# A change to a kernel

A Trainium2 kernel in raw Bass. Each change is traced through the code before it is run; then its result is given, and at the end why.

## The inputs

From the reference program:

~~~python
kernel_name = 'mk_adaln_d2_jaxref_r8_5ba522'
~~~

The reference program's inputs, by name, type and shape:

~~~text
L0_attn_x: float32 [2, 1024, 128]
L0_attn_w_qkv: float32 [384, 128]
L0_attn_b_qkv: float32 [384]
L0_attn_w_lepe: float32 [128, 1, 3]
L0_attn_b_lepe: float32 [128]
L0_ffn_wqkv: float32 [2, 128, 1536]
L0_ffn_q_scale: float32 [2, 64]
L0_ffn_k_scale: float32 [2, 64]
L0_ffn_wo: float32 [2, 512, 128]
L0_ffn_ln_g: float32 [2, 128]
L0_ffn_ln_b: float32 [2, 128]
L0_ffn_w1: float32 [2, 128, 682]
L0_ffn_b1: float32 [2, 682]
L0_ffn_w2: float32 [2, 341, 128]
L0_ffn_b2: float32 [2, 128]
L0_c: float32 [2, 128]
L0_wmod: float32 [128, 768]
L1_attn_Wq: float32 [128, 128]
L1_attn_bq: float32 [128]
L1_attn_Wk: float32 [128, 128]
L1_attn_bk: float32 [128]
L1_attn_Wv: float32 [128, 128]
L1_attn_bv: float32 [128]
L1_attn_gamma: float32 [128]
L1_attn_beta: float32 [128]
L1_ffn_Wg: float32 [4, 128, 4]
L1_ffn_bg: float32 [4, 4]
L1_ffn_W1: float32 [4, 128, 512]
L1_ffn_b1: float32 [4, 512]
L1_ffn_W2: float32 [4, 512, 128]
L1_ffn_b2: float32 [4, 128]
L1_c: float32 [2, 128]
L1_wmod: float32 [128, 768]
~~~

## The kernel

This version passes the check below. Parts that the changes do not touch are left out, as marked.

~~~python
from contextlib import ExitStack, contextmanager
import numpy as np
import concourse.bass as bass
import concourse.mybir as mybir
F32 = mybir.dt.float32
BF16 = mybir.dt.bfloat16
F32R = mybir.dt.float32r
ALU = mybir.AluOpType
ACT = mybir.ActivationFunctionType
AX = mybir.AxisListType
P = 128
BATCH, SEQ, DIM = 2, 1024, 128
TOK = BATCH * SEQ
CHUNK = 512
CHUNKS = TOK // CHUNK
TILES = TOK // P
SEQ_TILES = SEQ // P
EPS = 1e-5
HEADS, HEAD_DIM = 16, 8
# ... lines 20 to 26 stand in the diff
INNER = W_HEADS * W_DIM
PAIRS = W_HEADS // 2
QK_SCALE = 8.0
KEYS = P + WINDOW
MASKED = -1e37
# ... lines 32 to 36 left out
def low_part(dve, dst, src, high):
    return dve.tensor_tensor(dst, src, high.bitcast(F32), ALU.subtract)
# ... lines 39 to 42 left out
def shape_constants():
    f = np.float32
    c = {}
# ... lines 46 to 52 stand in the diff
    pair[W_DIM:, W_DIM:] = 1
    c["head_ones"] = pair
    select = np.zeros((P, EXPERTS, P), f)
    for e in range(EXPERTS):
        select[e:3 * EXPERTS:EXPERTS, e, :] = 1
    c["moe_select"] = select
    half = np.arange(0, HEAD_DIM, 2, dtype=f)
# ... lines 60 to 66 stand in the diff
    inv = (f(1.0) / f(10000.0) ** (half / f(W_DIM))).astype(f)
    t = np.arange(SEQ, dtype=f)
    freqs = t[:, None] * inv[None, :]
    base = ((half + f(0.4 * W_DIM)) / f(1.4 * W_DIM)).astype(f)
    power = (t - SEQ // 2) / f(WINDOW // 2)
# ... lines 72 to 80 left out
    first = np.where(j < WINDOW, f(MASKED), band).astype(f)
# ... lines 82 to 86 left out
def sems(nc, *names):
    return [nc.alloc_semaphore(n) for n in names]
@contextmanager
def scope(nc):
    before = nc.snapshot_sems()
    yield
    nc.clear_and_free_semaphores(nc.allocated_since(before))
    nc.all_engine_barrier()
@contextmanager
def rearmed(nc, *names):
    with scope(nc):
# ... lines 98 to 112 stand in the diff
        def _(sp):
            sp.dma_start(k.c[:, :], A["c"]).then_inc(c_in, 16)
            for l in range(2):
# ... lines 116 to 122 stand in the diff
            act.wait_ge(c_in, 16)
            act.activation(e[:, :], k.c[:, :], ACT.Exp, scale=-1.0).then_inc(exps, 1)
        @block.tensor
        def _(pe):
            pe.wait_ge(w_in, 32)
            pe.wait_ge(silu, 1)
            for l in range(2):
                for m in range(PARTS):
                    last = pe.matmul(ps[:, l, m, :], w[:, l, m * DIM:(m + 1) * DIM],
                                     s[:, l * BATCH:(l + 1) * BATCH], start=True, stop=True)
            last.then_inc(mods, 1)
        @block.vector
        def _(dve):
            n = [0]
            def link(ins):
                n[0] += 1
                ins.then_inc(chain, 1)
                dve.wait_ge(chain, n[0])
# ... lines 141 to 156 left out
def layer_norm(nc, k, tag, src, dst, scale, shift, residual=None, names=sems):
    mean, centred, squared, var, rooted, inverse, spread, scaled, shifted = names(nc, *(f"{tag}_{n}" for n in LN_SEMS))
    ctx = ExitStack()
    with ctx:
# ... lines 161 to 164 left out
        at = [slice(c * CHUNK, (c + 1) * CHUNK) for c in range(CHUNKS)]
# ... lines 166 to 168 left out
        block = ctx.enter_context(nc.Block())
# ... lines 170 to 215 left out
        def _(dve):
# ... lines 217 to 235 left out
            if residual:
                x, gate = residual
                for c in range(CHUNKS):
# ... lines 239 to 266 stand in the diff
    with ctx:
        def sb(name, shape, dt=F32):
            return ctx.enter_context(nc.sbuf_tensor(f"{tag}_{name}", shape, dt))
# ... lines 270 to 276 stand in the diff
            cos, sin = sb("cos", [P, SEQ]), sb("sin", [P, SEQ])
        else:
            same = sb("same", [P, TOK])
            vraw = sb("vraw", [P, TOK])
# ... lines 281 to 283 left out
        (tables_in,) = sems(nc, f"{tag}_tables_loaded")
# ... lines 285 to 288 left out
        def of(t, s):
            return t[:, s % 2, cols[s // 2]]
        block = ctx.enter_context(nc.Block())
        @block.sync
        def _(sp):
            for dst, src in loads:
                sp.dma_start(dst, src).then_inc(w_in, 16)
# ... lines 296 to 307 stand in the diff
            sp.wait_ge(stored, 16 * n)
        @block.tensor
        def _(pe):
            pe.wait_ge(w_in, 16 * len(loads))
            def project(s):
                if s >= 2:
                    pe.wait_ge(drained if rotary else operand, s - 1)
                pe.matmul(bank[s % 2], w[:, (s % 2) * DIM:(s % 2 + 1) * DIM], h[:, cols[s // 2]],
                          start=True, stop=True).then_inc(projected, 1)
            def swap_pairs(s):
# ... lines 318 to 320 left out
                if s >= 2:
                    pe.wait_ge(swap_drained, s - 1)
                pe.matmul(bank[2 + s % 2], swap[:, :], val[:, s, :], start=True, stop=True).then_inc(swapped, 1)
            def project_v(c):
                if c >= 2:
                    pe.wait_ge(v_done, c - 1)
# ... lines 327 to 346 left out
        def _(act):
            for dst, src in tables:
                act.dma_start(dst, src).then_inc(tables_in, 16)
            act.wait_ge(w_in, 16 * len(loads))
# ... lines 351 to 353 left out
            def biased(s):
                act.wait_ge(projected, s + 1)
                act.activation(val[:, s, :], bank[s % 2], ACT.Identity, bias=bias[:, s % 2:s % 2 + 1])\
                   .then_inc(operand, 1)
# ... lines 358 to 366 stand in the diff
                               bias=bias[:, 2:3]).then_inc(v_done, 1)
            def v_tok(c):
                act.wait_ge(v_turned, c + 1)
                b, t0 = c // 2, c % 2 * 4
# ... lines 371 to 385 stand in the diff
        def _(dve):
            dve.wait_ge(w_in, 16 * len(loads))
            def ramps(s):
# ... lines 389 to 391 left out
                dve.tensor_scalar(val[:, s, :], bank[s % 2], b, 0.0, ALU.add, ALU.max).then_inc(drained, 1)
            def times_cos(s):
                dve.wait_ge(feature, s + 1)
                if s == 0:
                    dve.wait_ge(tables_in, 16 * len(tables))
                dve.tensor_tensor(tmp[:, s, :], val[:, s, :], cos[:, pos(s)], ALU.mult).then_inc(cosined, 1)
            def times_sin(s):
# ... lines 399 to 407 stand in the diff
                if rotary and 1 <= s < NU + 1:
                    times_cos(s - 1)
# ... lines 410 to 416 stand in the diff
                    dve.tensor_tensor(same[:, cols[c]], vraw[:, cols[c]], vraw[:, cols[c]], ALU.is_equal)\
                       .then_inc(sined, 1)
                    dve.memset(k.v_ch[:, cols[c]], 0.0).then_inc(sined, 1)
                    dve.wait_ge(sined, 2 * c + 2)
                    dve.copy_predicated(k.v_ch[:, cols[c]], same[:, cols[c]].bitcast(mybir.dt.uint32),
                                        vraw[:, cols[c]]).then_inc(v_clean, 1)
        @block.gpsimd
        def _(pool):
            def feature_sum(s):
                pool.wait_ge(exped, s + 1)
                pool.wait_ge(drained, s + 1)
                pool.tensor_tensor(val[:, s, :], val[:, s, :], tmp[:, s, :], ALU.add).then_inc(feature, 1)
# ... lines 429 to 458 stand in the diff
        def sb(name, shape, dt=F32):
            return ctx.enter_context(nc.sbuf_tensor(f"{tag}_{name}", shape, dt))
        q_op, k_op, loaded = operands.q, operands.k, operands.loaded
# ... lines 462 to 470 stand in the diff
            stage_vo = [sb(f"v0_{r}", [P, SEQ_TILES, GROUP, 32]) for r in range(RING)]
            only_ones = sb("only_ones", [P, 32])
            diag = sb("diag", [P, 2, GROUP, P])
            triangle = sb("triangle", [P, P])
        st_bank = [k.psum[:, i, :] for i in range(3)]
        ring = [k.psum[:, 3 + 2 * i:5 + 2 * i, :].rearrange("p a n -> p (a n)") for i in range(2)]
        out_bank = k.psum[:, 7, :]
        def loop(engine, body):
            body(0, None, 0, 0)
            with engine.Fori(0, (UNITS - 2) // RING) as i:
                for u in range(RING):
                    body(i * RING + (u + 1), i * RING + u, i + (u + 1) // RING, (u + 1) % RING)
            body(UNITS - 1, UNITS - 2, (UNITS - 1) // RING, (UNITS - 1) % RING)
        def is_last(it):
            return isinstance(it, int) and it == UNITS - 1
        def entries(it):
# ... lines 487 to 560 stand in the diff
                    for t in range(4):
                        last = pe.transpose(buf[:, t * P:(t + 1) * P], sums[:, arg, t * P:(t + 1) * P], k.ident[:, :])
                last.then_inc(ring_ready, 1)
            def score(it, r, s, j):
                half, t = s // SEQ_TILES, s % SEQ_TILES
# ... lines 566 to 573 stand in the diff
                pe.wait_ge(exp_done, it * (GROUP * STEPS) + GROUP * (s + 1))
                if s == 0:
                    pe.wait_ge(v_staged, it + 1)
                if t == 0 and not (isinstance(it, int) and 2 * it + half == 0):
                    pe.wait_ge(evacuated, 2 * it + half)
                first, final = t == 0, t == SEQ_TILES - 1
# ... lines 580 to 589 left out
                if causal and 0 <= t - 4 * half < 4:
                    pe.wait_ge(masked, it * SEQ_TILES + t + 1)
                    at = (t - 4 * half) * P
                    for j in range(GROUP):
                        last = pe.matmul(out_bank[32 * j:32 * j + 32, at:at + P], stage_vo[r][:, t, j, :],
# ... lines 595 to 632 stand in the diff
        def _(act):
            def take_sums(it, half):
                act.wait_ge(pv_done, it * STEPS + (half + 1) * SEQ_TILES)
                act.activation(sums[:, half, :], out_bank, ACT.Copy).then_inc(evacuated, 1)
            def body(it, before, uses, r):
                for s in range(STEPS):
                    for j in range(GROUP):
                        e = GROUP * s + j
                        act.wait_ge(st_ready, it * (GROUP * STEPS) + e + 1)
                        if j == 0 and not (isinstance(it, int) and it * STEPS + s < PB):
                            act.wait_ge(pv_done, it * STEPS + s - PB + 1)
                        ins = act.activation(probs[:, s % PB, j, :], st_bank[(r + e) % 3], ACT.Exp, scale=scale)
                        ins.then_inc(exp_done, 1)
                        if j == 0 and s == 1 and before is not None:
                            take_sums(before, 1)
                        if j == 0 and s == SEQ_TILES + 1:
                            take_sums(it, 0)
                if is_last(it):
                    take_sums(it, 1)
# ... lines 652 to 659 stand in the diff
                    ins = dve.tensor_reduce(neg[:, t, j:j + 1], buf, AX.X, ALU.max, negate=True)
                    ins.then_inc(ring_free, 1)
                    if (arg + 1) % (MAXES // 2) == 0:
# ... lines 663 to 675 stand in the diff
                else:
                    tile = buf[:, 0:CHUNK].rearrange("p (t h c) -> p t h c", t=4, c=32)
                    if is_last(it):
                        dve.wait_ge(ring_free, base + n)
                    dve.reciprocal(rec[:, :, :], tile[:, :, :, HEAD_DIM]).then_inc(rec_done, 1)
                    dve.wait_ge(rec_done, 2 * it + arg + 1)
                    out = k.att[:, 4 * arg:4 * arg + 4, it, :].rearrange("p t (h c) -> p t h c", c=HEAD_DIM)
                    num = tile[:, :, :, 0:HEAD_DIM]
# ... lines 684 to 700 stand in the diff
        def _(pool):
# ... lines 702 to 708 stand in the diff
            n = len(stages)
            if causal:
# ... lines 711 to 713 left out
            for t in stage_v:
                pool.memset(t[:, :, :, HEAD_DIM:HEAD_DIM + 1], 1.0).then_inc(v_ready0, 1)
            n += RING
            if causal:
                pool.memset(only_ones[:, HEAD_DIM:HEAD_DIM + 1], 1.0).then_inc(v_ready0, 1)
                n += 1
            pool.wait_ge(v_ready0, n)
            def stage(it, r):
# ... lines 722 to 724 left out
                pool.tensor_copy(stage_v[r][:, :, :, 0:HEAD_DIM], src).then_inc(v_staged, 1)
# ... lines 726 to 746 left out
class Lepe:
    def __init__(self, nc, k, A, ctx):
        self.loaded, self.taps_done = sems(nc, "taps_loaded", "taps_done")
        self.tap = ctx.enter_context(nc.sbuf_tensor("lepe_taps", [P, 4], F32))
        self.acc = ctx.enter_context(nc.sbuf_tensor("lepe", [P, BATCH, SEQ], F32))
        self.term = ctx.enter_context(nc.sbuf_tensor("lepe_term", [P, BATCH, SEQ], F32))
        self.v = k.v_ch[:, :].rearrange("p (b n) -> p b n", b=BATCH)
        self.source = A["lepe"]
    def convolve(self, pool):
        tap, acc, term, v = self.tap, self.acc, self.term, self.v
# ... lines 757 to 773 left out
        def _(pe):
            for c in range(CHUNKS):
                b, t0 = c // 2, c % 2 * 4
                for t in range(4):
                    last = pe.transpose(k.psum[:, c, t * P:(t + 1) * P],
                                        k.att[:, t0 + t, b * GROUPS:(b + 1) * GROUPS, :].rearrange("p g c -> p (g c)"),
                                        k.ident[:, :])
                last.then_inc(turned, 1)
# ... lines 782 to 794 left out
def windowed_layers(nc, k, A, part):
    with ExitStack() as ctx:
        def sb(name, shape, dt=F32):
            return ctx.enter_context(nc.sbuf_tensor(f"win_{name}", shape, dt))
# ... lines 799 to 820 left out
        loaded, w_high, s.weights_loaded = sems(nc, "win_constants_loaded", "first_pair_weights_high",
                                                "layer_weights_loaded")
        with nc.Block() as block:
            @block.sync
            def _(sp):
                for dst, src in once:
                    sp.dma_start(dst, src).then_inc(loaded, 16)
            @block.gpsimd
            def _(pool):
                for e in range(2):
                    pool.memset(s.k_half[e][:, :], 0.0)
# ... lines 832 to 834 left out
            def _(dve):
                dve.wait_ge(loaded, 16 * len(once))
                split_pair_weights(dve, s, w_high, 0)
# ... lines 838 to 848 left out
            def _(dve):
                for b in range(BATCH):
                    at = slice(b * SEQ, (b + 1) * SEQ)
                    dve.scalar_tensor_tensor(k.x[:, at], s.y[:, at], part(0, 5)(b), k.x[:, at], ALU.mult, ALU.add)
SCALES, LN_G, LN_B, B2, B1_A, B1_G, COLS = 0, 4, 5, 6, 7, 10, 13
def shift_tokens(dve, s, done=None):
    half = DIM // 2
# ... lines 856 to 859 left out
    last = dve.memset(h[half:P, :, 0:1], 0.0)
# ... lines 861 to 870 left out
        def _(sp):
            sp.dma_start(s.cols[:, :], A["win_cols"][l]).then_inc(cols_loaded, 16)
            for dst, src in ((s.wo[:, :, :], A["win_wo"][l]), (s.w1[:, :], A["win_w1"][l]),
                             (s.w2[:, :, :], A["win_w2"][l])):
                sp.dma_start(dst, src).then_inc(s.weights_loaded, 16)
            sp.wait_ge(cols_loaded, 16)
        @block.vector
        def _(dve):
            shift_tokens(dve, s, shifted)
            dve.wait_ge(shifted, 1)
            for c in range(CHUNKS):
                at = slice(c * CHUNK, (c + 1) * CHUNK)
                high_part(dve, s.h_high[:, at], s.h[:, at]).then_inc(high, 1)
            for c in range(CHUNKS):
                at = slice(c * CHUNK, (c + 1) * CHUNK)
                dve.wait_ge(high, c + 1)
                low_part(dve, s.h_low[:, at], s.h[:, at], s.h_high[:, at])
def head_pair(nc, k, s, A, l, j):
# ... lines 889 to 891 left out
    with (rearmed(nc, "pair_projected", "pair_squared", "pair_sums", "pair_rooted", "pair_floored", "pair_inverse",
# ... lines 893 to 899 left out
          nc.sbuf_tensor("pair_sq", [P, 2, 2, CHUNK], F32) as sq,
          nc.sbuf_tensor("pair_tmp", [P, 2, 4, CHUNK], F32) as tmp,
          nc.sbuf_tensor("pair_first_root", [P, 1], F32) as first_root,
          nc.sbuf_tensor("win_sm", [P, NB, 2, KEYS], F32) as sm,
          nc.sbuf_tensor("win_p", [P, NB, 2, 2 * P], F32) as pr,
          nc.sbuf_tensor("win_pt", [P, NB, 2, 2, P], F32) as pt,
          nc.sbuf_tensor("win_max", [P, TILES, 2], F32) as mx,
          nc.sbuf_tensor("win_nb", [P, TILES, 2], F32) as nb,
          nc.sbuf_tensor("win_rs", [P, TILES, 2], F32) as rs,
          nc.sbuf_tensor("win_ri", [P, TILES, 2], F32) as ri,
# ... lines 910 to 924 left out
        def _(sp):
            sp.wait_ge(v_ready, CHUNKS)
            sp.dma_start(s.wj[:, :, :], A["win_wj"][l * PAIRS + (j + 1)]).then_inc(w_next, 16)
            sp.wait_ge(w_next, 16)
        @block.tensor
        def _(pe):
# ... lines 931 to 972 left out
            def score(i):
# ... lines 974 to 982 left out
            def turn(i):
# ... lines 984 to 1058 left out
        def _(dve):
            def parts(c, which):
# ... lines 1061 to 1079 left out
            def divide_k(c):
                dve.wait_ge(spread, c + 1)
                dve.wait_ge(k_sum, c + 1)
                for e in range(2):
                    rows = slice(e * W_DIM, (e + 1) * W_DIM)
# ... lines 1085 to 1144 left out
        def _(pe):
            pe.wait_ge(s.weights_loaded, 16 * LAYER_WEIGHTS * (l + 1))
            for c in range(CHUNKS):
                for j in range(PAIRS):
                    last = pe.matmul(k.psum[:, c, :], s.wo[:, j, :], s.o[:, j, c * CHUNK:(c + 1) * CHUNK],
                                     start=j == 0, stop=j == PAIRS - 1)
                last.then_inc(ready, 1)
# ... lines 1152 to 1163 left out
def geglu(nc, k, s):
    NT = len(HID_TILES)
    with (rearmed(nc, "ffn_h_high", "ffn_h_split", "ffn_a", "ffn_g", "ffn_gelu", "ffn_gated", "ffn_out", "ffn_added") as
          (high, split, a_ready, g_ready, gelu_done, gated, out_ready, added),
          nc.sbuf_tensor("ffn_gelu_x", [P, 2, NT, CHUNK], F32) as gelu,
          nc.sbuf_tensor("ffn_hidden", [P, 2, NT, CHUNK], F32) as hid,
# ... lines 1170 to 1200 left out
        def _(act):
            for c in range(CHUNKS):
                for i, m in enumerate(HID_TILES):
                    act.wait_ge(g_ready, NT * c + i + 1)
                    if c >= 2:
                        act.wait_ge(gated, NT * (c - 2) + i + 1)
                    act.activation(gelu[0:m, c % 2, i, :], k.psum[0:m, 3 + i, :], ACT.Gelu,
                                   bias=s.cols[0:m, B1_G + i:B1_G + i + 1]).then_inc(gelu_done, 1)
# ... lines 1209 to 1234 left out
def add_heads(nc, k, tag, h, once):
    loaded = sems(nc, *(f"{tag}_z_loaded{c}" for c in range(CHUNKS)))
    once_loaded, cleared, same_done, z_done, turned = sems(nc, *(f"{tag}_{n}" for n in (
        "once_loaded", "z_cleared", "z_compared", "z_guarded", "z_turned")))
    with (nc.sbuf_tensor(f"{tag}_z_raw", [P, TILES, DIM], F32) as raw,
          nc.sbuf_tensor(f"{tag}_z_same", [P, TILES, DIM], F32) as same,
          nc.sbuf_tensor(f"{tag}_z_tok", [P, TILES, DIM], F32) as z, nc.Block() as block):
        tiles = [slice(4 * c, 4 * c + 4) for c in range(CHUNKS)]
        @block.sync
        def _(sp):
            rows = k.z.rearrange("b h (n q) d -> (b h n) (q d)", q=DIM // HEAD_DIM)
            rows = rows.rearrange("(t p) c -> p t c", p=P)
            for c in range(CHUNKS):
                sp.dma_start(raw[:, tiles[c], :], rows[:, tiles[c], :]).then_inc(loaded[c], 16)
            sp.dma_start(*once).then_inc(once_loaded, 16)
            sp.wait_ge(once_loaded, 16)
        @block.tensor
        def _(pe):
            for c in range(CHUNKS):
                pe.wait_ge(z_done, c + 1)
                for t in range(4):
                    last = pe.transpose(k.psum[:, c, t * P:(t + 1) * P], z[:, 4 * c + t, :], k.ident[:, :])
                last.then_inc(turned, 1)
# ... lines 1258 to 1287 left out
def experts(nc, k, A, part):
    with ExitStack() as ctx:
        def sb(name, shape, dt=F32):
            return ctx.enter_context(nc.sbuf_tensor(f"moe_{name}", shape, dt))
# ... lines 1292 to 1302 left out
        rows = sb("weight_rows", [P, 2, CHUNK], BF16)
# ... lines 1304 to 1311 left out
        term = sb("term", [P, 2, CHUNK])
# ... lines 1313 to 1328 left out
        loaded, first_high, w2_high_done = sems(nc, "moe_loaded", "moe_first_high", "moe_w2_high")
        with nc.Block() as block:
            @block.sync
            def _(sp):
                for dst, src in loads:
                    sp.dma_start(dst, src).then_inc(loaded, 16)
            @block.gpsimd
            def _(pool):
                pool.memset(rows[:, :, :], 0.0)
# ... lines 1338 to 1340 left out
            def _(dve):
                high_part(dve, cur_high[:, :], cur[:, :]).then_inc(first_high, 1)
                dve.wait_ge(loaded, 16 * len(loads))
                high_part(dve, w1_high[:, :, :], w1[:, :, :]).then_inc(first_high, 1)
                dve.wait_ge(first_high, 2)
                low_part(dve, cur_low[:, :], cur[:, :], cur_high[:, :])
                low_part(dve, w1_low[:, :, :], w1[:, :, :], w1_high[:, :, :])
            @block.gpsimd
            def _(pool):
                pool.wait_ge(loaded, 16 * len(loads))
                pool.tensor_copy(select[:, :, :], select32[:, :, :])
                pool.wait_ge(w2_high_done, 1)
                pool.tensor_tensor(w2_low[:, :, :, :], w2[:, :, :, :], w2_high[:, :, :, :].bitcast(F32), ALU.subtract)
            @block.scalar
            def _(act):
                act.wait_ge(loaded, 16 * len(loads))
                act.activation(w2_high[:, :, :, :], w2[:, :, :, :], ACT.Copy).then_inc(w2_high_done, 1)
# ... lines 1358 to 1543 left out
            def _(dve):
                for c in range(CHUNKS):
                    dve.scalar_tensor_tensor(k.x[:, cols[c]], cur[:, cols[c]], part(1, 5)(c * CHUNK // SEQ),
                                             k.x[:, cols[c]], ALU.mult, ALU.add)
def build(nc, A, out, stages="ABCD"):
    k = Core()
    k.A = A
    with ExitStack() as ctx:
        def sb(name, shape, dt=F32):
            return ctx.enter_context(nc.sbuf_tensor(name, shape, dt))
        k.x = sb("x_ch", [P, TOK])
        k.ident = sb("ident", [P, P])
        k.ident_bf = sb("ident_bf", [P, P], BF16)
        k.ones_mean = sb("ones_mean_sb", [P, P])
        k.c = sb("c_cols", [P, 2 * BATCH])
# ... lines 1559 to 1565 stand in the diff
        def part(l, i):
            return lambda b: m[:, l, i, b:b + 1]
        if "A" in stages:
            with scope(nc), ExitStack() as a:
                k.v_ch = a.enter_context(nc.sbuf_tensor("v_ch0", [P, TOK], F32))
# ... lines 1571 to 1573 left out
                with ExitStack() as ring:
                    operands = OperandRing(nc, k, "att0", ring)
                    with nc.sbuf_tensor("h0", [P, TOK], F32) as h:
# ... lines 1577 to 1589 left out
        (stored,) = sems(nc, "x_stored")
        with nc.Block() as block:
            @block.sync
            def _(sp):
                sp.dma_start(out, k.x[:, :]).then_inc(stored, 16)
                sp.wait_ge(stored, 16)
def lay_out(inputs):
    i = {n: np.asarray(a) for n, a in inputs.items()}
    f = np.ascontiguousarray
    A = dict(shape_constants())
# ... lines 1600 to 1613 stand in the diff
    A["moe_b1"] = f(i["L1_ffn_b1"].reshape(EXPERTS, FF_TILES, P).transpose(2, 0, 1))
    A["moe_b2"] = f(i["L1_ffn_b2"].T)
    A["moe_wg"] = f(i["L1_ffn_Wg"].transpose(1, 0, 2))
    A["moe_bg"] = f(np.broadcast_to(i["L1_ffn_bg"][None], (P, ROUNDS, EXPERTS)))
    rot = (np.arange(W_DIM) + W_DIM // 2) % W_DIM
# ... lines 1619 to 1642 left out
    A = {n[3:]: nc.dram_tensor(n, a.shape, mybir.dt.from_np(a.dtype), kind="ExternalInput").ap()
         for n, a in arrays.items()}
# ... lines 1645 to 1648 left out
~~~

## The check

Each version is built for the chip and then run in the instruction-level simulator with its race detector on. The run must end, and the outputs must be finite and agree with the reference within bounds. A version can fail by a data race, a semaphore race, a deadlock, NaN or inf, wrong values, a read of memory that it has not written, or a refusal by the build. The simulator fills memory that was never written with NaN and refuses most reads of bytes that still belong to an earlier tile.

## Change 1, to the kernel above

~~~diff
--- before.py
+++ after.py
@@ -20,7 +20,9 @@
 GROUP = 4
 GROUPS = HEADS // GROUP
 UNITS = GROUPS * BATCH
-SPLIT_ROWS = 9 * HEAD_DIM
+TERMS = 3
+HEAD_ROWS = 32
+SPLIT_ROWS = TERMS * HEAD_DIM
 ROWS = SPLIT_ROWS + 2
 RING = 3
 DEPTH, W_HEADS, W_DIM, WINDOW, HID = 2, 8, 64, 64, 341
@@ -46,7 +48,7 @@
     c["identity"] = np.eye(P, dtype=f)
     c["ones_mean"] = np.full((P, P), 1.0 / P, f)
     swap = np.zeros((P, P), f)
-    swap[np.arange(P), np.arange(P) ^ GROUP] = 1
+    swap[np.arange(P), np.arange(P) ^ 1] = 1
     c["pair_swap"] = swap
     pair = np.zeros((P, P), f)
     pair[:W_DIM, :W_DIM] = 1
@@ -60,7 +62,7 @@
     div = np.exp(half * f(-np.log(10000.0) / HEAD_DIM)).astype(f)
     ang = np.arange(SEQ, dtype=f)[:, None] * div
     cos, sin = np.cos(ang).astype(f), np.sin(ang).astype(f)
-    d = np.arange(P) // GROUP % HEAD_DIM
+    d = np.arange(P) % HEAD_DIM
     c["rope_cos"] = np.ascontiguousarray(cos[:, d // 2].T)
     c["rope_sin"] = np.ascontiguousarray((sin[:, d // 2] * np.where(d % 2, 1, -1).astype(f)).T)
     half = np.arange(0, W_DIM, 2, dtype=f)
@@ -98,15 +100,16 @@
         yield sems(nc, *names)
 def prologue(nc, k, A):
     PARTS = 6
-    c_in, w_in, ident_in, loaded, silu, mods, exps, chain = sems(
+    c_in, w_in, ident_in, loaded, silu, mods, exps, chain, ones_made, pads_stored = sems(
         nc, "c_loaded", "wmod_loaded", "identity_loaded", "residents_loaded", "silu_ready", "mod_ready", "exp_ready",
-        "mod_chain")
+        "mod_chain", "ones_made", "pad_rows_stored")
     ctx = ExitStack()
     with ctx:
         w = ctx.enter_context(nc.sbuf_tensor("wmod", [P, 2, PARTS * DIM], F32))
         e = ctx.enter_context(nc.sbuf_tensor("silu_tmp", [P, 4], F32))
         s = ctx.enter_context(nc.sbuf_tensor("silu_c", [P, 4], F32))
         t = ctx.enter_context(nc.sbuf_tensor("gate_tmp", [P, 2, 2, BATCH], F32))
+        ones = ctx.enter_context(nc.sbuf_tensor("pad_ones", [P, SEQ], F32R))
         ps = k.psum[:, 0, 0:2 * PARTS * BATCH].rearrange("p (l m b) -> p l m b", l=2, b=BATCH)
         block = ctx.enter_context(nc.Block())
         @block.sync
@@ -116,7 +119,15 @@
                 sp.dma_start(w[:, l, :], A[f"wmod{l}"]).then_inc(w_in, 16)
             sp.dma_start(k.ident[:, :], A["identity"]).then_inc(ident_in, 16)
             sp.dma_start(k.ones_mean[:, :], A["ones_mean"]).then_inc(loaded, 16)
+            sp.wait_ge(ones_made, 1)
+            for which in range(2):
+                for b in range(BATCH):
+                    sp.dma_start(k.parts[which, b, :, SPLIT_ROWS:HEAD_ROWS, :], ones[:, :].bitcast(F32)).then_inc(pads_stored, 16)
             sp.wait_ge(loaded, 32)
+            sp.wait_ge(pads_stored, 16 * 2 * BATCH)
+        @block.gpsimd
+        def _(pool):
+            pool.memset(ones[:, :], 1.0).then_inc(ones_made, 1)
         @block.scalar
         def _(act):
             act.dma_start(k.x[:, :], A["x"]).then_inc(loaded, 16)
@@ -239,28 +250,24 @@
                     dve.wait_ge(shifted, c + 1)
                     dve.scalar_tensor_tensor(x[:, at[c]], dst[:, at[c]], gate(c * CHUNK // SEQ), x[:, at[c]],
                                              ALU.mult, ALU.add)
+TERM_PARTS = ((0, 0, 1), (0, 1, 0))
 class OperandRing:
     def __init__(self, nc, k, tag, ctx):
         def tiles(name):
-            return [ctx.enter_context(nc.sbuf_tensor(f"{tag}_{name}{r}", [ROWS, GROUP, SEQ], BF16))
-                    for r in range(RING)]
+            return [ctx.enter_context(nc.sbuf_tensor(f"{tag}_{name}{r}", [P, SEQ], F32R)) for r in range(RING)]
         self.parts = k.parts
         self.q, self.k = tiles("q_op"), tiles("k_op")
         self.loaded = sems(nc, *(f"{tag}_operands_loaded{r}" for r in range(RING)))
     def load(self, sp, unit):
-        r = unit % RING
-        for a in range(3):
-            rows = slice(3 * HEAD_DIM * a, 3 * HEAD_DIM * (a + 1))
-            part_q = self.parts[0, a, unit // GROUPS, unit % GROUPS].rearrange("d h t -> d (h t)")
-            sp.dma_start(self.q[r][rows].rearrange("p h t -> p (h t)"),
-                         part_q.unsqueeze(0).broadcast_to([3, HEAD_DIM, GROUP * SEQ])).then_inc(self.loaded[r], 16)
-            parts_k = self.parts[1, :, unit // GROUPS, unit % GROUPS].rearrange("c d h t -> c d (h t)")
-            sp.dma_start(self.k[r][rows].rearrange("p h t -> p (h t)"), parts_k).then_inc(self.loaded[r], 16)
+        r, heads = unit % RING, slice(unit % GROUPS * GROUP, (unit % GROUPS + 1) * GROUP)
+        for which, tile in enumerate((self.q[r], self.k[r])):
+            sp.dma_start(tile[:, :].bitcast(F32), self.parts[which, unit // GROUPS, heads].rearrange("h x t -> (h x) t"))\
+              .then_inc(self.loaded[r], 16)
 def project_heads(nc, k, tag, h, A, rotary, operands):
     (w_in, projected, drained, floored, exped, feature, swapped, swap_drained, cosined, sined, operand, hi_done,
-     rest1, mid_done, lo_done, stored, v_ps, v_done, v_turned, v_tok_done, v_clean) = sems(nc, *(f"{tag}_{n}" for n in (
+     lo_done, stored, v_ps, v_done, v_turned, v_tok_done, v_clean) = sems(nc, *(f"{tag}_{n}" for n in (
         "weights_loaded", "projected", "projection_drained", "floored", "exp_done", "feature_ready", "pair_swapped",
-        "swap_drained", "cos_done", "sin_done", "operand_ready", "hi_done", "rest1_done", "mid_done", "lo_done",
+        "swap_drained", "cos_done", "sin_done", "operand_ready", "hi_done", "lo_done",
         "parts_stored", "v_projected", "v_ready", "v_turned", "v_tok_ready", "v_clean")))
     NU = 2 * CHUNKS
     ctx = ExitStack()
@@ -270,7 +277,7 @@
         w = sb("w", [P, 3 * DIM])
         bias = sb("b", [P, 3])
         val = sb("val", [P, NU, CHUNK])
-        part = [sb(n, [P, 2, TOK], BF16) for n in ("hi", "mid", "lo")]
+        part = [sb(n, [P, 2, TOK], F32R) for n in ("hi", "lo")]
         if rotary:
             tmp = sb("tmp", [P, NU, CHUNK])
             swap = sb("swap", [P, P])
@@ -296,12 +303,15 @@
             n = 0
             for b in range(BATCH):
                 done = NU // BATCH * (b + 1)
-                for i, part_done in enumerate((hi_done, mid_done, lo_done)):
+                for i, part_done in enumerate((hi_done, lo_done)):
                     sp.wait_ge(part_done, done)
                     for which in range(2):
-                        sp.dma_start(k.parts[which, i, b].rearrange("g d h t -> (g d h) t"),
-                                     part[i][:, which, b * SEQ:(b + 1) * SEQ]).then_inc(stored, 16)
-                        n += 1
+                        for term in range(TERMS):
+                            if TERM_PARTS[which][term] == i:
+                                sp.dma_start(k.parts[which, b, :, term * HEAD_DIM:(term + 1) * HEAD_DIM, :],
+                                             part[i][:, which, b * SEQ:(b + 1) * SEQ].bitcast(F32))\
+                                    .then_inc(stored, 16)
+                                n += 1
                 if b == 0:
                     sp.wait_ge(stored, 16 * n)
                     operands.load(sp, 0)
@@ -358,9 +368,6 @@
             def hi(s):
                 act.wait_ge(operand, s + 1)
                 act.activation(of(part[0], s), val[:, s, :], ACT.Copy).then_inc(hi_done, 1)
-            def mid(s):
-                act.wait_ge(rest1, s + 1)
-                act.activation(of(part[1], s), val[:, s, :], ACT.Copy).then_inc(mid_done, 1)
             def v_bias(c):
                 act.wait_ge(v_ps, c + 1)
                 act.activation((k.v_ch if rotary else vraw)[:, cols[c]], bank[4 + c % 2], ACT.Identity,
@@ -371,15 +378,13 @@
                 act.activation(k.v_tok[:, t0:t0 + 4, b * GROUPS:(b + 1) * GROUPS, :],
                                bank[6 + c % 2].rearrange("p (t g c) -> p t g c", t=4, c=32), ACT.Copy)\
                    .then_inc(v_tok_done, 1)
-            for s in range(NU + 4):
+            for s in range(NU + 3):
                 if s < NU:
                     (exp_low if rotary else biased)(s)
                 if s % 2 == 0 and s < NU:
                     v_bias(s // 2)
-                if 3 <= s < NU + 3:
+                if s >= 3:
                     hi(s - 3)
-                if s >= 4:
-                    mid(s - 4)
                 if s % 2 == 1 and 3 <= s < NU + 2:
                     v_tok((s - 3) // 2)
         @block.vector
@@ -399,9 +404,9 @@
                 dve.wait_ge(swapped, s + 1)
                 dve.wait_ge(cosined, s + 1)
                 dve.tensor_tensor(val[:, s, :], bank[2 + s % 2], sin[:, pos(s)], ALU.mult).then_inc(swap_drained, 1)
-            def less_hi(s):
+            def lo(s):
                 dve.wait_ge(hi_done, s + 1)
-                dve.tensor_tensor(val[:, s, :], val[:, s, :], of(part[0], s), ALU.subtract).then_inc(rest1, 1)
+                low_part(dve, of(part[1], s), val[:, s, :], of(part[0], s)).then_inc(lo_done, 1)
             for s in range(NU + 4):
                 if rotary and s < NU:
                     ramps(s)
@@ -410,7 +415,7 @@
                 if rotary and 2 <= s < NU + 2:
                     times_sin(s - 2)
                 if s >= 4:
-                    less_hi(s - 4)
+                    lo(s - 4)
                 if not rotary and s % 2 == 1 and s < NU:
                     c = s // 2
                     dve.wait_ge(v_done, c + 1)
@@ -429,30 +434,27 @@
             def rotary_sum(s):
                 pool.wait_ge(swap_drained, s + 1)
                 pool.tensor_tensor(val[:, s, :], val[:, s, :], tmp[:, s, :], ALU.add).then_inc(operand, 1)
-            def lo(s):
-                pool.wait_ge(mid_done, s + 1)
-                pool.tensor_tensor(of(part[2], s), val[:, s, :], of(part[1], s), ALU.subtract).then_inc(lo_done, 1)
-            for s in range(NU + 4):
-                if rotary and s < NU:
-                    feature_sum(s)
-                if rotary and 2 <= s < NU + 2:
-                    rotary_sum(s - 2)
-                if s >= 4:
-                    lo(s - 4)
+            if rotary:
+                for s in range(NU + 2):
+                    if s < NU:
+                        feature_sum(s)
+                    if s >= 2:
+                        rotary_sum(s - 2)
 def attention(nc, k, tag, scale, causal, operands, pool_aside=None):
-    (ones_set, hm_ready, ring_ready, ring_free, st_ready, exp_done, pv_done,
+    (hm_ready, ring_ready, ring_free, st_ready, exp_done, pv_done,
      v_staged, v_ready0, masked, evacuated, hi_done, rec_done, tri_loaded) = sems(
         nc, *(f"{tag}_{n}" for n in (
-            "ones_set", "max_parts_ready", "ring_filled",
+            "max_parts_ready", "ring_filled",
             "ring_drained", "scores_ready", "exp_done", "values_added", "v_staged", "v_cleared",
             "diagonal_masked", "sums_evacuated", "max_hi_done", "reciprocal_ready",
             "triangle_loaded")))
-    z_stored, ones_made = sems(nc, f"{tag}_z_stored", f"{tag}_ones_made")
+    (z_stored,) = sems(nc, f"{tag}_z_stored")
     m_rows = sems(nc, *(f"{tag}_max_rows_loaded{half}" for half in range(2)))
     STEPS = 2 * SEQ_TILES
     MAXES = GROUP * SEQ_TILES
     ENTRIES = MAXES + 2 + 2
-    FIRST = MAXES + 2
+    AHEAD = 22
+    FIRST = AHEAD + 1
     PB = 4
     ctx = ExitStack()
     with ctx:
@@ -462,9 +464,8 @@
         probs = sb("probs", [P, PB, GROUP, CHUNK])
         stage_v = [sb(f"v1_{r}", [P, SEQ_TILES, GROUP, 32]) for r in range(RING)]
         neg = sb("neg_max", [P, SEQ_TILES, GROUP])
-        neg_parts = sb("neg_parts", [P, SEQ_TILES, 2, GROUP], BF16)
-        one_rows = sb("one_rows", [2, GROUP, SEQ], BF16)
-        neg_rows = sb("neg_rows", [2 * GROUP, SEQ], BF16)
+        neg_parts = sb("neg_parts", [P, SEQ_TILES, GROUP, 2], BF16)
+        neg_rows = sb("neg_rows", [2 * GROUP, SEQ], F32R)
         sums = sb("sums", [P, 2, CHUNK])
         rec = sb("rec", [P, 4, GROUP])
         if causal:
@@ -487,74 +488,76 @@
             first, last = isinstance(it, int) and it == 0, is_last(it)
             out = []
             for s in range(STEPS):
-                if not last:
-                    out += [(s, "max", 2 * s), (s, "max", 2 * s + 1)]
+                for arg in (2 * s + AHEAD, 2 * s + 1 + AHEAD):
+                    if arg < MAXES:
+                        out.append((s, "max", arg, 0))
+                    elif not last:
+                        out.append((s, "max", arg - MAXES, 1))
                 if s == 1 and not first:
-                    out.append((s, "turn", 1))
-                if s == 2 and not first:
-                    out.append((s, "rows", 1))
+                    out.append((s, "turn", 1, -1))
+                if s == 5:
+                    out.append((s, "rows", 1, 0))
                 if s == SEQ_TILES + 1:
-                    out.append((s, "turn", 0))
-                if s == SEQ_TILES + 2 and not last:
-                    out.append((s, "rows", 0))
+                    out.append((s, "turn", 0, 0))
+                if s == SEQ_TILES + 5 and not last:
+                    out.append((s, "rows", 0, 1))
             return out
         def base_of(it):
-            return FIRST if isinstance(it, int) and it == 0 else it * ENTRIES + (FIRST - 2)
+            return FIRST if isinstance(it, int) and it == 0 else it * ENTRIES + (FIRST - 1)
+        def parity(it):
+            return FIRST % 2 if isinstance(it, int) and it == 0 else (FIRST + ENTRIES - 1) % 2
         def max_at(arg):
             half, rest = arg // (MAXES // 2), arg % (MAXES // 2)
-            return rest // 4, 4 * half + rest % 4
+            return (2, 0, 3, 1)[rest % 4], 4 * half + rest // 4
         def done(it, kind, arg):
-            return base_of(it) + [e[1:] for e in entries(it)].index((kind, arg)) + 1
+            return base_of(it) + [e[1:3] for e in entries(it)].index((kind, arg)) + 1
         block = ctx.enter_context(nc.Block())
         @block.sync
         def _(sp):
             def rows(it, half):
-                sp.wait_ge(ring_free, FIRST if it == 0 else done(it, "rows", 1) if half else done(it - 1, "rows", 0))
-                sp.dma_start(q_op[it % RING][SPLIT_ROWS:ROWS, :, half * CHUNK:(half + 1) * CHUNK],
-                             neg_rows[:, half * CHUNK:(half + 1) * CHUNK]).then_inc(m_rows[half], 16)
+                sp.wait_ge(ring_free, FIRST if it + half == 0 else done(it, "rows", 1) if half else done(it - 1, "rows", 0))
+                for j in range(GROUP):
+                    sp.dma_start(q_op[it % RING][HEAD_ROWS * j + SPLIT_ROWS:HEAD_ROWS * j + ROWS,
+                                                 half * CHUNK:(half + 1) * CHUNK].bitcast(F32),
+                                 neg_rows[2 * j:2 * j + 2, half * CHUNK:(half + 1) * CHUNK].bitcast(F32)).then_inc(m_rows[half], 16)
             def store_z(it):
                 b, g = it // GROUPS, it % GROUPS
                 sp.wait_ge(ring_free, done(it, "turn", 0) + 1 if is_last(it) else done(it + 1, "turn", 1))
                 for j in range(GROUP):
                     sp.dma_start(k.z[b, g * GROUP + j].rearrange("(t p) d -> p t d", p=P),
                                  k.att[:, :, it, j * HEAD_DIM:(j + 1) * HEAD_DIM]).then_inc(z_stored, 16)
-            sp.wait_ge(ones_made, 1)
-            for r in range(RING):
-                sp.dma_start(k_op[r][SPLIT_ROWS:ROWS], one_rows[:, :, :]).then_inc(ones_set, 16)
             for unit in range(1, RING):
                 operands.load(sp, unit)
             rows(0, 0)
-            rows(0, 1)
             for it in range(UNITS):
+                rows(it, 1)
                 if it + 1 < UNITS:
                     rows(it + 1, 0)
                 if it + RING < UNITS:
                     sp.wait_ge(exp_done, GROUP * STEPS * (it + 1))
                     operands.load(sp, it + RING)
-                if it + 1 < UNITS:
-                    rows(it + 1, 1)
                 if causal:
                     store_z(it)
             if causal:
                 sp.wait_ge(z_stored, 16 * GROUP * UNITS)
         @block.tensor
         def _(pe):
-            def entry(n, base, kind, arg, it, r=None):
-                buf = ring[n % 2]
+            def claim(n, base, odd):
                 if not (isinstance(base, int) and base + n < 2):
                     pe.wait_ge(ring_free, base + n - 1)
-                if kind == "max":
-                    j, t = max_at(arg)
-                    for half in range(2):
-                        last = pe.matmul(buf[:, half * CHUNK:(half + 1) * CHUNK],
-                                         q_op[r][0:SPLIT_ROWS, j, t * P:(t + 1) * P],
-                                         k_op[r][0:SPLIT_ROWS, j, half * CHUNK:(half + 1) * CHUNK],
-                                         start=True, stop=True)
-                elif kind == "rows":
+                return ring[(n + odd) % 2]
+            def max_half(buf, arg, r, half):
+                j, t = max_at(arg)
+                rows = slice(HEAD_ROWS * j, HEAD_ROWS * j + SPLIT_ROWS)
+                return pe.matmul(buf[:, half * CHUNK:(half + 1) * CHUNK], q_op[r][rows, t * P:(t + 1) * P],
+                                 k_op[r][rows, half * CHUNK:(half + 1) * CHUNK], start=True, stop=True)
+            def entry(n, base, odd, kind, arg, it):
+                buf = claim(n, base, odd)
+                if kind == "rows":
                     pe.wait_ge(hm_ready, 2 * it + arg + 1)
                     for t in range(4):
                         last = pe.matmul(buf[0:2 * GROUP, t * P:(t + 1) * P],
-                                         neg_parts[:, arg * 4 + t, :, :].rearrange("p c h -> p (c h)"),
+                                         neg_parts[:, arg * 4 + t, :, :].rearrange("p h c -> p (h c)"),
                                          k.ident_bf[:, :], start=True, stop=True)
                 else:
                     pe.wait_ge(evacuated, 2 * it + arg + 1)
@@ -566,8 +569,9 @@
                 e = GROUP * s + j
                 if not (isinstance(it, int) and GROUP * STEPS * it + e < 3):
                     pe.wait_ge(exp_done, it * (GROUP * STEPS) + e - 2)
-                mm = pe.matmul(st_bank[(r + e) % 3], k_op[r][:, j, t * P:(t + 1) * P],
-                               q_op[r][:, j, half * CHUNK:(half + 1) * CHUNK], start=True, stop=True)
+                rows = slice(HEAD_ROWS * j, HEAD_ROWS * j + ROWS)
+                mm = pe.matmul(st_bank[(r + e) % 3], k_op[r][rows, t * P:(t + 1) * P],
+                               q_op[r][rows, half * CHUNK:(half + 1) * CHUNK], start=True, stop=True)
                 mm.then_inc(st_ready, 1)
             def values(it, r, s):
                 half, t = s // SEQ_TILES, s % SEQ_TILES
@@ -595,38 +599,45 @@
                                          diag[:, t % 2, j, :], start=False, stop=final, skip_group_check=True)
                 last.then_inc(pv_done, 1)
             def body(it, before, uses, r):
-                base = base_of(it)
+                base, odd = base_of(it), parity(it)
                 todo = list(enumerate(entries(it)))
-                if isinstance(it, int) and it == 0:
-                    pe.wait_ge(ones_set, 16 * RING)
                 for s in range(STEPS):
                     if s % SEQ_TILES == 0:
-                        pe.wait_ge(m_rows[s // SEQ_TILES], 16 * (it + 1))
-                    for j in range(GROUP):
+                        pe.wait_ge(m_rows[s // SEQ_TILES], 16 * GROUP * (it + 1))
+                    for j in range(0, GROUP, 2):
+                        n, (at, kind, arg, later) = todo[0] if todo else (0, (s + 1, "", 0, 0))
                         score(it, r, s, j)
-                        if j % 2 == 1 and not is_last(it):
-                            n, (_, kind, arg) = todo.pop(0)
-                            if n == 0:
-                                pe.wait_ge(loaded[(r + 1) % RING], 96 * (uses + (r + 1) // RING + 1))
-                            entry(n, base, kind, arg, None, (r + 1) % RING)
+                        if at == s:
+                            todo.pop(0)
+                            if later and arg == 0:
+                                pe.wait_ge(loaded[(r + 1) % RING], 32 * (uses + (r + 1) // RING + 1))
+                            buf = claim(n, base, odd)
+                            max_half(buf, arg, (r + later) % RING, 0)
+                        score(it, r, s, j + 1)
+                        if at == s:
+                            max_half(buf, arg, (r + later) % RING, 1).then_inc(ring_ready, 1)
                     if s >= 1:
                         values(it, r, s - 1)
                     elif before is not None:
                         values(before, (r - 1) % RING, STEPS - 1)
                     while todo and todo[0][1][0] == s:
-                        n, (_, kind, arg) = todo.pop(0)
-                        late = (kind, arg) == ("turn", 1)
-                        ahead = (kind, arg) == ("rows", 0)
-                        entry(n, base, kind, arg, before if late else it + 1 if ahead else it)
+                        n, (_, kind, arg, later) = todo.pop(0)
+                        entry(n, base, odd, kind, arg, before if later < 0 else it + later)
                 if is_last(it):
                     values(it, r, STEPS - 1)
-                    entry(3, base, "turn", 1, it)
+                    entry(len(entries(it)), base, odd, "turn", 1, it)
             def first():
-                pe.wait_ge(loaded[0], 96)
-                for n in range(MAXES):
-                    entry(n, 0, "max", n, 0, 0)
-                entry(MAXES, 0, "rows", 0, 0)
-                entry(MAXES + 1, 0, "rows", 1, 0)
+                pe.wait_ge(loaded[0], 32)
+                n = 0
+                for arg in range(AHEAD):
+                    buf = claim(n, 0, 0)
+                    for half in range(2):
+                        last = max_half(buf, arg, 0, half)
+                    last.then_inc(ring_ready, 1)
+                    n += 1
+                    if arg == MAXES // 2 + 1:
+                        entry(n, 0, 0, "rows", 0, 0)
+                        n += 1
             first()
             loop(pe, body)
         @block.scalar
@@ -652,8 +663,8 @@
             loop(act, body)
         @block.vector
         def _(dve):
-            def entry(n, base, kind, arg, it):
-                buf = ring[n % 2]
+            def entry(n, base, odd, kind, arg, it):
+                buf = ring[(n + odd) % 2]
                 dve.wait_ge(ring_ready, base + n + 1)
                 if kind == "max":
                     j, t = max_at(arg)
@@ -663,13 +674,13 @@
                         half = arg // (MAXES // 2)
                         at = slice(4 * half, 4 * half + 4)
                         dve.wait_ge(ring_free, base + n + 1)
-                        dve.tensor_copy(neg_parts[:, at, 0, :], neg[:, at, :]).then_inc(hi_done, 1)
+                        dve.tensor_copy(neg_parts[:, at, :, 0], neg[:, at, :]).then_inc(hi_done, 1)
                         dve.wait_ge(hi_done, 2 * it + half + 1)
-                        dve.tensor_tensor(neg_parts[:, at, 1, :], neg[:, at, :], neg_parts[:, at, 0, :], ALU.subtract)\
+                        dve.tensor_tensor(neg_parts[:, at, :, 1], neg[:, at, :], neg_parts[:, at, :, 0], ALU.subtract)\
                            .then_inc(hm_ready, 1)
                 elif kind == "rows":
                     if not (isinstance(it, int) and it == 0):
-                        dve.wait_ge(m_rows[arg], 16 * it)
+                        dve.wait_ge(m_rows[arg], 16 * GROUP * it)
                     dve.wait_ge(hm_ready, 2 * it + arg + 1)
                     dve.tensor_copy(neg_rows[:, arg * CHUNK:(arg + 1) * CHUNK], buf[0:2 * GROUP, 0:CHUNK])\
                        .then_inc(ring_free, 1)
@@ -684,17 +695,19 @@
                     by = rec[:, :, :].unsqueeze(3).broadcast_to([P, 4, GROUP, HEAD_DIM])
                     dve.tensor_tensor(out, num, by, ALU.mult).then_inc(ring_free, 1)
             def body(it, before, uses, r):
-                for n, (s, kind, arg) in enumerate(entries(it)):
-                    of_unit = it + 1 if kind == "max" or (kind, arg) == ("rows", 0) else \
-                        before if (kind, arg) == ("turn", 1) else it
-                    entry(n, base_of(it), kind, arg, of_unit)
+                odd = parity(it)
+                for n, (s, kind, arg, later) in enumerate(entries(it)):
+                    entry(n, base_of(it), odd, kind, arg, before if later < 0 else it + later)
                 if is_last(it):
-                    entry(3, base_of(it), "turn", 1, it)
+                    entry(len(entries(it)), base_of(it), odd, "turn", 1, it)
             def first():
-                for n in range(MAXES):
-                    entry(n, 0, "max", n, 0)
-                entry(MAXES, 0, "rows", 0, 0)
-                entry(MAXES + 1, 0, "rows", 1, 0)
+                n = 0
+                for arg in range(AHEAD):
+                    entry(n, 0, 0, "max", arg, 0)
+                    n += 1
+                    if arg == MAXES // 2 + 1:
+                        entry(n, 0, 0, "rows", 0, 0)
+                        n += 1
             first()
             loop(dve, body)
         @block.gpsimd
@@ -702,7 +715,6 @@
             if causal:
                 pool.dma_start(triangle[:, :], k.A["triangle"]).then_inc(tri_loaded, 16)
                 pool.wait_ge(tri_loaded, 16)
-            pool.memset(one_rows[:, :, :], 1.0).then_inc(ones_made, 1)
             stages = stage_v + (stage_vo if causal else [])
             for t in stages:
                 pool.memset(t[:, :, :, :], 0.0).then_inc(v_ready0, 1)
@@ -1559,7 +1571,7 @@
         k.eps = sb("eps", [P, 1])
         k.mod = sb("mod", [P, 2, 6, BATCH])
         k.psum = ctx.enter_context(nc.psum_tensor("psum", [P, 8, 512], F32))
-        k.parts = nc.dram_tensor("qk_parts", (2, 3, BATCH, GROUPS, HEAD_DIM, GROUP, SEQ), BF16).ap()
+        k.parts = nc.dram_tensor("qk_parts", (2, BATCH, HEADS, HEAD_ROWS, SEQ), F32).ap()
         k.z = nc.dram_tensor("z_heads", (BATCH, HEADS, SEQ, HEAD_DIM), F32).ap()
         prologue(nc, k, A)
         m = k.mod
@@ -1600,14 +1612,11 @@
     A["x"] = f(i["L0_attn_x"].reshape(TOK, DIM).T)
     A["c"] = f(np.concatenate([i["L0_c"], i["L1_c"]]).T)
     A["wmod0"], A["wmod1"] = i["L0_wmod"], i["L1_wmod"]
-    def by_channel(t):
-        qk = t[..., :2 * DIM].reshape(t.shape[:-1] + (2, GROUPS, GROUP, HEAD_DIM)).swapaxes(-1, -2)
-        return np.concatenate([qk.reshape(t.shape[:-1] + (2 * DIM,)), t[..., 2 * DIM:]], -1)
-    A["rot_w"] = f(by_channel(i["L0_attn_w_qkv"].T))
-    A["rot_b"] = f(by_channel(i["L0_attn_b_qkv"]).reshape(3, DIM).T)
+    A["rot_w"] = f(i["L0_attn_w_qkv"].T)
+    A["rot_b"] = f(i["L0_attn_b_qkv"].reshape(3, DIM).T)
     A["lepe"] = f(np.concatenate([i["L0_attn_w_lepe"][:, 0, :], i["L0_attn_b_lepe"][:, None]], 1))
-    A["plain_w"] = f(by_channel(np.concatenate([i[f"L1_attn_W{n}"].T for n in "qkv"], 1)))
-    A["plain_b"] = f(by_channel(np.concatenate([i[f"L1_attn_b{n}"] for n in "qkv"])).reshape(3, DIM).T)
+    A["plain_w"] = f(np.concatenate([i[f"L1_attn_W{n}"].T for n in "qkv"], 1))
+    A["plain_b"] = f(np.concatenate([i[f"L1_attn_b{n}"] for n in "qkv"]).reshape(3, DIM).T)
     A["norm_cols"] = f(np.stack([i["L1_attn_gamma"], i["L1_attn_beta"]], 1))
     A["moe_w1"] = f(i["L1_ffn_W1"].transpose(1, 0, 2))
     A["moe_w2"] = f(i["L1_ffn_W2"].reshape(EXPERTS, FF_TILES, P, DIM).transpose(2, 0, 1, 3))
~~~

### Trace

1. The diff in order.
- Constants: `SPLIT_ROWS` goes from 72 to 24, `HEAD_ROWS` = 32, `ROWS` = 26. The pair swap and rope tables go to natural channel order.
- `prologue`: pool fills `ones`, and SP stores it into rows 24:32 of `k.parts` (`ones_made`, `pads_stored`).
- `OperandRing`: tiles become `[P, SEQ]` F32R, with one DMA per tile, so `loaded` rises by 32 per unit.
- `project_heads`: hi, mid and lo become hi and lo. `lo` moves to DVE; `mid` and pool's `lo` go.
- `attention`: `AHEAD` = 22 and `FIRST` = 23. `entries` gains a fourth field, `parity` and `claim` are new, and `max_at` is permuted. The row DMAs become four per half, so `m_rows` rises by 64. PE `body` interleaves max halves between scores.
- DRAM `qk_parts` is reshaped, and `lay_out` drops `by_channel`.

2. Operand algebra. `TERM_PARTS = ((0, 0, 1), (0, 1, 0))` gives q = hi, hi, lo and k = hi, lo, hi, so the product is hi·hi + hi·lo + lo·hi. Rows 24 and 25 hold ones in k and the negative max in q. Head j starts at partition 32j, a permitted row start. `swap` with `^ 1` agrees with `d = np.arange(P) % HEAD_DIM`.

3. Pads. Who writes rows 24:32 of `k.parts` before the first load? SP waits `ones_made` >= 1, issues four DMAs of 16 each, then waits `pads_stored` >= 64 before the block ends. Those bytes are written in time.

4. Parts and space. `lo(s)` on DVE waits `hi_done` >= s+1, which itself follows `operand`. SP waits `hi_done` and `lo_done` at 4 and 8 (NU = 8). Each of the three term slots of q and k is stored exactly once. The removed `rest1` rewrote `val`; nothing now rewrites it after `hi`. Per partition, hi and lo take 32 KiB against 24 KiB, while the six operand tiles fall from 8 KiB to 4 KiB each, so space shrinks overall.

5. Can a load overwrite the max rows already placed in q? `load` now covers rows 24:26 as well. `rows(it + 1, 0)` waits on `ring_free` at a rows entry. PE issued that entry after waiting `loaded[(r + 1) % RING]` at 32 × (uses + …). Unit 0 uses `pe.wait_ge(loaded[0], 32)`, then `FIRST`. Reuse of a slot waits `exp_done` >= 64(it+1), after the last score of that unit. Load, row DMA and reuse are ordered.

6. Counts in the ring. `first()` has args 0..17 as n = 0..17, rows 0 as n = 18, args 18..21 as n = 19..22: 23 entries, equal to `FIRST`. Unit 0 has 32 max, rows 1, turn 0 and rows 0 = 35. Unit 1 starts at 36 + 22 = 58 = 23 + 35. Parity is 1 for unit 0 and 0 afterwards, and `ENTRIES` = 36 is even. Buffers and counts agree.

7. Max readiness. Arg 31 of the current unit comes at s = 4 (2·4 + 1 + 22) and rows 1 at s = 5. Arg 15 of the next unit comes at s = 12 and rows 0 at s = 13. Both `hm_ready` waits are met. SP issues `rows(it, 1)` before `rows(it + 1, 0)`, and the score at s = 8 waits `m_rows[1]` >= 64(it+1). No cycle is seen here.

8. A middle trip of PE `body`. Every s has exactly two max entries at the head of `todo`, and j = 0 and j = 2 pop them. The trailing `while` then takes turn or rows. At s = 5 the args are 32 and 33, that is 0 and 1 with later = 1, and the `loaded` wait fires on arg 0. The trip is sound.

9. The last trip, it = 7. `entries` emits a max only for arg < 32, so s = 0..4 give ten. The rest are (1, "turn", 1, -1), (5, "rows", 1, 0) and (9, "turn", 0, 0): 13 in all. Can the score loop pop something that is not a max? At s = 5, j = 0 the head of `todo` is (5, "rows", 1, 0). The test is only `if at == s:`; `kind` is unpacked but never compared. PE runs `todo.pop(0)`, claims the buffer and calls `max_half(buf, 1, r, 0)`, then the second half with `.then_inc(ring_ready, 1)`. The matmuls for the negative max rows are never issued.

10. What DVE does with it. DVE walks the list by kind: at that n it takes the "rows" branch, and `tensor_copy(neg_rows[...], buf[0:2 * GROUP, 0:CHUNK])` copies raw scores of head 0 (arg 1 gives j = 0, t = 0). SP sends these to rows 24:26 of all four heads of unit 7, half 1. Each query column then gets two unrelated raw scores, instead of minus its max. A per-query shift common to all keys would cancel in the softmax, short of overflow, so this alone may be harmless.

11. At s = 9, j = 0 the head is (9, "turn", 0, 0), popped the same way: `max_half(buf, 0, r, 0)` runs with j = 2, t = 0. The four transposes of `sums[:, 0, ...]` are skipped. DVE takes the turn branch, inverts `tile[:, :, :, HEAD_DIM]`, which is a raw score, and writes `k.att[:, 0:4, 7, :]` as ratios of raw scores. That is the attention output for unit 7, token tiles 0..3, and it does not cancel.

12. Could this hang or race first? Each mistaken entry still claims through `ring_free` and increments `ring_ready` once, so counts hold. The final call uses n = 13 = `len(entries(it))`. The mistaken matmuls read rows 0:24 of loaded operands, disjoint from the row DMA, and write all 1024 columns of a claimed buffer, so nothing unwritten is read. The dropped waits on `hm_ready` and `evacuated` guarded reads that no longer happen.

13. Finite or not? The divisor is an ordinary dot product, unlikely to be exactly zero. The exponent's wrong shift is two raw scores times `scale`; overflow would need very large scores, and the inputs are not printed.

14. Weighing. The fault of step 11 is certain on every schedule, in both attention calls, and corrupts group 3 of batch 1 for 512 tokens. The forecast is finite output that disagrees with the reference; inf from the wrong shift is the lesser possibility.

Verdict before the run: it gives wrong values (chance of passing: 3 in 100).

### Result

The version was refused by the build.

~~~text
AssertionError: memset: ap has dtype dt.float32r, which MEMSET cannot write (the compiler back end fails NEFF generation with NCC_IXCG864, an ISA check); memset a float32 bitcast of the access pattern instead, ap.bitcast(dt.float32), which fills it with the constant's float32 bits (a float32r matmul truncates the low 12 mantissa bits of whatever the tile holds)
  line 1655, in kernel: build(nc, A, out)
  line 1576, in build: prologue(nc, k, A)
  line 128, in prologue: @block.gpsimd
  line 130, in _: pool.memset(ones[:, :], 1.0).then_inc(ones_made, 1)
~~~

## Trying a fix

The message says that MEMSET cannot write dtype float32r and asks for a float32 bitcast. The call is `pool.memset(ones[:, :], 1.0)`, reached from `prologue`; change 1 added it together with `ones`, declared `[P, SEQ], F32R`. No step of the trace tested the dtype of that write. The repair has to let the memset see F32. A bitcast at the call suffices, as the four pad DMAs already read `ones` through one; no other printed memset added by the change writes F32R. The build stopped before the fault of steps 9 to 11 could show: on trip 7, `if at == s:` pops `rows` at s = 5 and `turn` at s = 9 as if they were maxes. Both tests need `kind == "max"`, so that the trailing `while` issues those entries.

~~~diff
--- before.py
+++ after.py
@@ -128,5 +128,5 @@
         @block.gpsimd
         def _(pool):
-            pool.memset(ones[:, :], 1.0).then_inc(ones_made, 1)
+            pool.memset(ones[:, :].bitcast(F32), 1.0).then_inc(ones_made, 1)
         @block.scalar
         def _(act):
@@ -608,5 +608,5 @@
                         n, (at, kind, arg, later) = todo[0] if todo else (0, (s + 1, "", 0, 0))
                         score(it, r, s, j)
-                        if at == s:
+                        if at == s and kind == "max":
                             todo.pop(0)
                             if later and arg == 0:
@@ -615,5 +615,5 @@
                             max_half(buf, arg, (r + later) % RING, 0)
                         score(it, r, s, j + 1)
-                        if at == s:
+                        if at == s and kind == "max":
                             max_half(buf, arg, (r + later) % RING, 1).then_inc(ring_ready, 1)
                     if s >= 1:
~~~

The bitcast stores the same 1.0 words with a permitted dtype and moves no count. With the kind tested, unit 7 issues ten maxes, then its rows and turn entries from the `while`, in the order DVE expects, and `ring_ready` still rises 13 times before the final turn. The waits on `hm_ready` and `evacuated` return and are met. The remaining risk is another build rule, for example on the reshaped DMAs, or the precision of the two-part split. Chance of passing: 77 in 100.

The patched version passed the check.

The run confirms both edits together: the version builds, finishes and agrees with the reference; it was not run on a chip. Neither edit was run alone, so the wrong values of unit 7 were predicted and not seen. The patch cures the refused memset for the check, since the same 1.0 pattern is now written as float32. It gives up nothing of the change, and the printed code shows no other place to mend.

## Why change 1 failed

The deciding rule comes from the message: a memset may not write through a float32r access pattern, whatever constant it fills. Before the change the ones rows came from `one_rows`, a BF16 tile, so the rule was never met.

The second fault has its own rule: PE and DVE walk one list of entries and must give each entry the same kind. DVE dispatches by kind. PE's paired branch looked only at `at`, which is enough while two max entries head every step, as in units 0 to 6, and not in unit 7 from s = 5. The old PE loop skipped its paired branch on the last trip with `not is_last(it)`, and that guard was dropped when max entries entered unit 7.

On a chip. The build refuses this version, so no program exists and nothing reaches a chip.

The trace in hindsight. Step 3 visited the right place, asking who writes rows 24:32 of `k.parts`, and checked only the order of the writes. It took the memset's operand as legal without setting the declared `F32R` against the instruction. The declaration, the memset and the bitcast in the DMA stand close together in one printed function.

Steps 9 and 11 describe a second fault that follows from the code, and the patched version mends it too. Its effect on the values was never run. Step 14 ranked it first, though `prologue` is built earlier and a refusal there comes before any value. The verdict of failure was right, and the kind of failure was not.

To carry over. When a change adds a tile of dtype float32r, check the dtype against each instruction that writes it, and a `memset` first of all. A refusal by the build, in whichever function, is met before any wrong value, because no value exists until the whole kernel is built.
